# A change to a kernel

A Trainium2 kernel in raw Bass. Each change is traced through the code before it is run; then its result is given, and at the end why.

## The inputs

From the reference program:

~~~python
kernel_name = 'mk_decoder_postln_d4_seqx_r4_2c54ce'
~~~

The reference program's inputs, by name, type and shape:

~~~text
x: float32 [8, 256, 256]
ctx_1024: float32 [8, 120, 256]
fside_SxS2_0: float32 [256, 120]
mask_BxSxS2_ik1: int32 [8, 256, 120]
mask_BxS2_if0: int32 [8, 120]
L0_attn_Wq: float32 [256, 256]
L0_attn_bq: float32 [256]
L0_attn_Wk: float32 [256, 256]
L0_attn_bk: float32 [256]
L0_attn_Wv: float32 [256, 256]
L0_attn_bv: float32 [256]
L0_attn_Wo: float32 [256, 256]
L0_attn_bo: float32 [256]
L0_xattn_Wq: float32 [256, 256]
L0_xattn_bq: float32 [256]
L0_xattn_Wk: float32 [256, 256]
L0_xattn_bk: float32 [256]
L0_xattn_Wv: float32 [256, 256]
L0_xattn_bv: float32 [256]
L0_ffn_Wg: float32 [256, 8]
L0_ffn_W_in: float32 [8, 256, 1024]
L0_ffn_W_out: float32 [8, 512, 256]
L1_attn_w_lqkv: float32 [128, 384]
L1_attn_b_lqkv: float32 [384]
L1_attn_w_gqkv: float32 [128, 384]
L1_attn_b_gqkv: float32 [384]
L1_attn_w_comp: float32 [1024, 256]
L1_attn_b_comp: float32 [256]
L1_attn_w_lproj: float32 [128, 128]
L1_attn_b_lproj: float32 [128]
L1_attn_w_gproj: float32 [128, 128]
L1_attn_b_gproj: float32 [128]
L1_attn_w_gate: float32 [256, 2]
L1_attn_b_gate: float32 [2]
L1_xattn_WQ: float32 [16, 256, 16]
L1_xattn_WK: float32 [16, 256, 16]
L1_xattn_WV: float32 [16, 256, 16]
L1_xattn_WO: float32 [256, 256]
L1_ffn_weight: float32 [256, 256]
L1_ffn_bias: float32 [256]
L2_attn_proj_w: float32 [256, 768]
L2_attn_proj_b: float32 [768]
L2_attn_filter_time: float32 [2, 1, 512, 256]
L2_xattn_Wq: float32 [256, 256]
L2_xattn_bq: float32 [256]
L2_xattn_Wk: float32 [256, 256]
L2_xattn_bk: float32 [256]
L2_xattn_Wv: float32 [256, 256]
L2_xattn_bv: float32 [256]
L2_xattn_random_weights: float32 [256, 256]
L2_xattn_random_bias: float32 [256]
L2_ffn_router_W: float32 [256, 15]
L2_ffn_router_b: float32 [15]
L2_ffn_sW1: float32 [256, 256]
L2_ffn_sb1: float32 [256]
L2_ffn_sW2: float32 [256, 256]
L2_ffn_sb2: float32 [256]
L2_ffn_eW1: float32 [15, 256, 256]
L2_ffn_eb1: float32 [15, 256]
L2_ffn_eW2: float32 [15, 256, 256]
L2_ffn_eb2: float32 [15, 256]
L3_attn_Wq: float32 [256, 256]
L3_attn_bq: float32 [256]
L3_attn_Wk: float32 [256, 256]
L3_attn_bk: float32 [256]
L3_attn_Wv: float32 [256, 2048]
L3_attn_bv: float32 [2048]
L3_attn_gamma: float32 [256]
L3_attn_beta: float32 [256]
L3_xattn_Wq: float32 [256, 256]
L3_xattn_Wk: float32 [256, 256]
L3_xattn_Wv: float32 [256, 256]
L3_xattn_gq: float32 [16]
L3_xattn_bq: float32 [16]
L3_xattn_gk: float32 [16]
L3_xattn_bk: float32 [16]
L3_xattn_Wp: float32 [256, 256]
L3_xattn_bp: float32 [256]
L3_ffn_wqkv: float32 [2, 256, 1536]
L3_ffn_q_scale: float32 [2, 64]
L3_ffn_k_scale: float32 [2, 64]
L3_ffn_wo: float32 [2, 512, 256]
L3_ffn_ln_g: float32 [2, 256]
L3_ffn_ln_b: float32 [2, 256]
L3_ffn_w1: float32 [2, 256, 1364]
L3_ffn_b1: float32 [2, 1364]
L3_ffn_w2: float32 [2, 682, 256]
L3_ffn_b2: float32 [2, 256]
~~~

## The kernel

This version passes the check below. Parts that the changes do not touch are left out, as marked.

~~~python
from contextlib import ExitStack, contextmanager
import numpy as np
import concourse.bass as bass
from concourse import mybir
F32 = mybir.dt.float32
BF16 = mybir.dt.bfloat16
I32 = mybir.dt.int32
U32 = mybir.dt.uint32
ALU = mybir.AluOpType
ACT = mybir.ActivationFunctionType
AX = mybir.AxisListType
P = 128
B, L, D = 8, 256, 256
LC = 120
T = B * L
TILES = T // P
# ... lines 17 to 20 left out
KT = D // P
# ... lines 22 to 27 left out
    S = Names()
    S.x_copied = S.q_stored = sem("x_copied_or_q_stored")
    S.max_done = S.k_normed = sem("max_done_or_k_normed")
    S.probs_done = S.scalar_step = sem("probs_done_or_scalar_step")
    S.out_done = S.x_in_used = sem("out_done_or_x_in_used")
    S.out_stored = S.q_squared = sem("out_stored_or_q_squared")
    S.y_done = S.gate_stored = sem("y_done_or_gate_stored")
    S.residual_done = S.blank_done = sem("residual_done_or_blank_done")
    S.var_done = sem("var_done")
    S.rstd_done = sem("rstd_done")
    S.xT_done = sem("xT_done")
    S.vector_step = S.mu_done = sem("vector_step_or_mu_done")
    S.pool_step = sem("pool_step")
    S.aux_done = S.v_done = sem("aux_done_or_v_done")
    S.aux_stored = S.probsT_done = sem("aux_stored_or_probsT_done")
    S.hid_done = S.slots_loaded_0 = sem("hid_done_or_slots_loaded_0")
    S.hid_stored = S.slots_loaded_1 = sem("hid_stored_or_slots_loaded_1")
    S.x_normed = sem("x_normed")
    S.xT_stored = sem("xT_stored")
    S.stats_done = sem("stats_done")
    S.mean_done = sem("mean_done")
    S.y_added = S.gelu_done = sem("y_added_or_gelu_done")
    S.table_done = S.slots_loaded_2 = S.last_copied = sem("table_done_or_slots_loaded_2_or_last_copied")
    S.slot_done = S.k_stored = sem("slot_done_or_k_stored")
    S.hot_done = S.v_stored = sem("hot_done_or_v_stored")
    S.share_done = S.scores_done = sem("share_done_or_scores_done")
    S.shareT_done = S.oT_done = sem("shareT_done_or_oT_done")
    S.shareT_stored = S.oT_stored = sem("shareT_stored_or_oT_stored")
    S.row_turned = S.outT_stored = sem("row_turned_or_outT_stored")
    S.row_stored = S.out_turned = sem("row_stored_or_out_turned")
    S.inner_done = S.pair0_stored = sem("inner_done_or_pair0_stored")
    S.inner_stored = S.pair1_stored = sem("inner_stored_or_pair1_stored")
    S.back_summed = S.side_added = sem("back_summed_or_side_added")
    S.mid_stored = S.q_done = sem("mid_stored_or_q_done")
    S.mid_turned = S.k_done = sem("mid_turned_or_k_done")
    S.back_loaded_0 = S.sums_done = sem("back_loaded_0_or_sums_done")
    S.back_loaded_1 = S.k_squared = sem("back_loaded_1_or_k_squared")
    S.back_loaded_2 = S.q_summed = sem("back_loaded_2_or_q_summed")
    S.back_loaded_3 = S.k_summed = sem("back_loaded_3_or_k_summed")
    S.row_loaded_0 = S.rq_done = sem("row_loaded_0_or_rq_done")
    S.row_loaded_1 = S.rk_done = sem("row_loaded_1_or_rk_done")
    S.row_loaded_2 = S.q_rotated = sem("row_loaded_2_or_q_rotated")
    S.row_loaded_3 = S.gate_done = sem("row_loaded_3_or_gate_done")
    S.row_loaded_4 = S.xc_stored = sem("row_loaded_4_or_xc_stored")
    S.row_loaded_5 = S.sq_stored = sem("row_loaded_5_or_sq_stored")
    S.row_loaded_6 = S.spread_done = sem("row_loaded_6_or_spread_done")
    S.row_loaded_7 = S.root_done = sem("row_loaded_7_or_root_done")
    S.bias_loaded_0 = S.inverse_done = sem("bias_loaded_0_or_inverse_done")
    S.bias_loaded_1 = S.xc_scaled = sem("bias_loaded_1_or_xc_scaled")
    S.bias_loaded_2 = S.xn_stored = sem("bias_loaded_2_or_xn_stored")
    S.bias_loaded_3 = S.bias_added = sem("bias_loaded_3_or_bias_added")
    S.bias_loaded_4 = sem("bias_loaded_4")
    S.bias_loaded_5 = sem("bias_loaded_5")
    return S, [S.x_copied, S.bias_loaded_5], 52
def signals_of_odd_turns(sem):
    S = Names()
    S.qk_done = S.oT_stored = sem("odd_qk_done_or_oT_stored")
    S.q_stored = S.gk_done = sem("odd_q_stored_or_gk_done")
    S.k_stored = sem("odd_k_stored")
    S.v_done = sem("odd_v_done")
    S.v_stored = sem("odd_v_stored")
    S.scores_done = sem("odd_scores_done")
    S.max_done = S.gk_stored = sem("odd_max_done_or_gk_stored")
    S.probs_done = sem("odd_probs_done")
    S.probsT_done = sem("odd_probsT_done")
    S.probsT_stored = S.hid_done = sem("odd_probsT_stored_or_hid_done")
    S.out_done = sem("odd_out_done")
    S.y_done = sem("odd_y_done")
    S.residual_done = sem("odd_residual_done")
    S.var_done = S.k_normed = sem("odd_var_done_or_k_normed")
    S.rstd_done = S.q_squared = sem("odd_rstd_done_or_q_squared")
    S.xT_done = sem("odd_xT_done")
    S.vector_step = sem("odd_vector_step")
    S.scalar_step = S.back0_stored = sem("odd_scalar_step_or_back0_stored")
    S.pool_step = S.gv_done = sem("odd_pool_step_or_gv_done")
    S.aux_done = S.oT_done = sem("odd_aux_done_or_oT_done")
    S.aux_stored = S.gv_stored = sem("odd_aux_stored_or_gv_stored")
    S.hid_stored = S.back1_stored = sem("odd_hid_stored_or_back1_stored")
    S.x_normed = S.k_squared = sem("odd_x_normed_or_k_squared")
    S.side_added = sem("odd_side_added")
    S.xT_stored = sem("odd_xT_stored")
    S.q_done = S.cg_done = sem("odd_q_done_or_cg_done")
    S.k_done = S.cg_stored = sem("odd_k_done_or_cg_stored")
    S.q_rotated = S.pre_stats = sem("odd_q_rotated_or_pre_stats")
    S.q_turned = S.pre_mean = sem("odd_q_turned_or_pre_mean")
    S.stats_done = S.q_summed = sem("odd_stats_done_or_q_summed")
    S.mean_done = S.k_summed = sem("odd_mean_done_or_k_summed")
    S.y_added = S.rq_done = sem("odd_y_added_or_rq_done")
    S.sums_done = S.rk_done = sem("odd_sums_done_or_rk_done")
    S.spread_done = S.k_straight = sem("odd_spread_done_or_k_straight")
# ... lines 118 to 319 left out
def run_stages(nc, K, first, second, start):
    signals = K.S
    def program_of(a, b, engine):
        later = b(engine)
        for t, _ in enumerate(a(engine)):
# ... lines 325 to 377 left out
def mm(nc, out, pairs):
    for i, (lhsT, rhs) in enumerate(pairs):
        ins = nc.tensor.matmul(out, lhsT, rhs, start=(i == 0), stop=(i == len(pairs) - 1))
    return ins
def keep_busy(nc, K, bank, calls):
    for _ in range(calls):
        nc.tensor.matmul(bank[:, 0:P], K.ident[:], K.ident[:], start=True, stop=True)
# ... lines 385 to 566 left out
def softmax_scalar(nc, a, K, C, b, outT):
    S = K.S
    for u in range(C.units + LAG + 1 + 1):
        if u < C.units:
# ... lines 571 to 574 left out
            for n, (c, w, total) in enumerate(C.rows(u)):
# ... lines 576 to 585 left out
def softmax_vector(nc, v, K, C, b):
# ... lines 587 to 595 left out
    for u in range(C.units + LAG + 3 + 1):
        if u < C.units:
# ... lines 598 to 614 left out
            else:
                for n, (c, w, _) in enumerate(rows):
# ... lines 617 to 1167 left out
        yield
        for t in range(STEPS):
            if (b := at_step(t, 1, B)) is not None:
                store_qk(b)
            if (b := at_step(t - 1, 1, B)) is not None:
                c.exps(a, b)
            if (b := at_step(t - 4, 1, B)) is not None:
                c.store_x(a, b)
            yield
    def vector(v):
        def kept(b):
            nc.vector.tensor_scalar(keep[:, b % 2, :, :], mask[:, 2 * b:2 * b + 2, :], 0.0, None, ALU.not_equal
                                    ).then_inc(S.aux_stored, 1)
        def hide(b):
            v.wait_ge(S.scores_done, b + 1)
            v.wait_ge(S.aux_stored, b + 1)
            v.wait_ge(S.gate_done, b + 1)
            if b >= 2:
                v.wait_ge(S.probs_done, b - 1)
            nc.vector.tensor_tensor(hidden[:, b % 2, :, :],
                                    K.bank[c.SCORES][:, 0:2 * LC].rearrange("p (i k) -> p i k", i=2),
                                    keep[:, b % 2, :, :], ALU.mult).then_inc(S.side_added, 1)
            v.wait_ge(S.side_added, b + 1)
            nc.vector.tensor_tensor(hidden[:, b % 2, :, :], hidden[:, b % 2, :, :], gone[:, b % 2, :, :], ALU.add
                                    ).then_inc(S.hid_stored, 1)
            v.wait_ge(S.hid_stored, b + 1)
            c.maxima(v, b)
        weights_are_in(v, K, 1)
        v.wait_ge(K.mask_loaded, 16)
        yield
        for t in range(STEPS):
            if (b := at_step(t - 2, 1, B)) is not None:
                c.store_probs(v, b)
            if (b := at_step(t - 1, 1, B)) is not None:
                hide(b)
            if (b := at_step(t, 1, B)) is not None:
                if b >= 2:
                    v.wait_ge(S.hid_stored, b - 1)
                kept(b)
            if (b := at_step(t, 1, B)) is not None:
                c.store_values(v, b)
            if (b := at_step(t - 3, 1, B)) is not None:
                c.normalise(v, b)
            if (b := at_step(t - 2, 1, B)) is not None:
                c.residual(v, b)
            yield
    program = Names()
    program.sync, program.gpsimd, program.tensor, program.scalar, program.vector = sync, gpsimd, tensor, scalar, vector
    program.end = A.at
    return program
def linear_and_cross(nc, K):
    earlier = K.S
    first = linear_attention(nc, K)
    K.S_next = signals_after_linear(earlier)
    K.S = K.S_next
    second = cross_attention(nc, K, first, earlier)
    K.S = earlier
    run_stages(nc, K, first, second, 35)
def mixture_top2(nc, K):
    W, S, A = weights_of(K, 2), K.S, Arena(K)
    E, TOP, HT, RINGX, AHEAD = 8, 2, 4, 12, 12
    CAPACITY = -(-2 * T * 5 // (E * 4))
    EACH = CAPACITY // P
    assert CAPACITY == EACH * P
    ALL = TOP * TILES * E
    PARTS = [(e, first, n) for e in range(E) for first, n in ((0, 3), (3, EACH - 3))]
    GROUPED, RING = len(PARTS), 4
    WIDE, SLOTS, FAR = 3 * P, E * EACH, float(2 * TOP * T)
    padded = A(KT, 32)
    lT = A(GROUP)
    prob = A(TILES, E)
    best, where, wheref = A(TILES, 8), A(TILES, 8, dt=U32), A(TILES, 8)
    top, total = A(TILES), A(TILES)
    experts = A(E)
    hot, hot16 = A(TOP, TILES, E), A(TOP, TILES, E, dt=BF16)
    counts, run, keep = A(E, TOP, TILES), A(E, TOP, TILES), A(E, TOP, TILES)
    before16, ones16 = A(P, dt=BF16), A(P, dt=BF16)
    place, none, share = A(TOP, TILES), A(TOP, TILES), A(TOP, TILES)
    high, low, serial = A(TOP, TILES), A(TOP, TILES), A(TOP, TILES)
    numbers, lanes = A(SLOTS), A(P)
# ... lines 1248 to 1254 stand in the diff
    got = [K.weights[:, r * 2 * TOP * D:(r + 1) * 2 * TOP * D] for r in range(4)]
    assert PLACE[2] == 0 and 8 * TOP * D <= HIGH
    flat = "p e c i -> p (e c i)"
    tiles = [(q, i) for q in range(GROUPED) for i in range(PARTS[q][2])]
    tiles_before = [sum(n for _, _, n in PARTS[:q]) for q in range(GROUPED + 1)]
    STEPS = HT * (GROUPED + 2)
    back_loaded = [S.back_loaded_0, S.back_loaded_1, S.back_loaded_2, S.back_loaded_3]
    tokens_listed, backs_listed, low_done, entries_done = (S.slots_loaded_0, S.slots_loaded_1, S.slots_loaded_2,
                                                           S.bias_loaded_4)
    with turn(nc, K) as block:
        @block.sync
        def _(sp):
            follow_weights(sp, K, 2)
            for r in range(RING):
                sp.wait_ge(K.sent_top2[r], 16 * len(range(r, E * EACH, RING)))
            by_token = K.rows_back[0:TOP * T, :].rearrange("(b i p c) d -> b p i (c d)", b=B, i=2, p=P)
            for b in range(B):
                if b >= 4:
                    sp.wait_ge(S.back_summed, b - 3)
                sp.dma_start(got[b % 4].rearrange("p (i c) -> p i c", i=2), by_token[b]
                             ).then_inc(back_loaded[b % 4], 16)
        @block.gpsimd
        def _(p):
            nc.gpsimd.memset(padded, 0.0).then_inc(S.pool_step, 1)
            nc.gpsimd.iota(experts, pattern=[[1, E]], base=0, channel_multiplier=0,
                           allow_small_or_imprecise_dtypes=True)
            nc.gpsimd.memset(ones16, 1.0)
            nc.gpsimd.memset(before16, 1.0).then_inc(S.pool_step, 1)
            nc.gpsimd.memset(keep, 1.0).then_inc(S.pool_step, 1)
            p.wait_ge(S.pool_step, 3)
            nc.gpsimd.affine_select(out=before16, in_=before16, compare_op=ALU.is_gt, fill=0.0, base=0,
                                    pattern=[[1, P]], channel_multiplier=-1)
            nc.gpsimd.memset(keep[:, :, 0, 0:1], 0.0)
            nc.gpsimd.iota(numbers, pattern=[[1, SLOTS]], base=0, channel_multiplier=0,
                           allow_small_or_imprecise_dtypes=True)
            nc.gpsimd.iota(lanes, pattern=[[1, P]], base=0, channel_multiplier=0,
                           allow_small_or_imprecise_dtypes=True)
            for c in range(TOP):
                ins = nc.gpsimd.iota(serial[:, c, :], pattern=[[TOP * P, TILES]], base=c + 1, channel_multiplier=TOP,
                                     allow_small_or_imprecise_dtypes=True)
            ins.then_inc(S.pool_step, 1)
            def gather(j):
                if j >= RINGX:
                    p.wait_ge(S.row_stored, j - RINGX + 1)
                nc.gpsimd.indirect_dma_start(xt[:, j % RINGX, :], None, K.x_routed,
                                             bass.IndirectOffsetOnAxis(ap=token[:, j:j + 1], axis=0),
                                             bounds_check=T - 1, oob_is_err=False).then_inc(K.gathered[j // 2 % (RINGX // 2)], 16)
            p.wait_ge(K.x_routed_stored, 16 * B)
            p.wait_ge(K.back_cleared, 16)
            p.wait_ge(tokens_listed, 1)
            for j in range(AHEAD):
                gather(j)
            p.wait_ge(backs_listed, 1)
            for j in range(SLOTS):
                if j + AHEAD < SLOTS:
                    gather(j + AHEAD)
                r = j % RING
                p.wait_ge(S.out_stored, j + 1)
                nc.gpsimd.indirect_dma_start(K.rows_back, bass.IndirectOffsetOnAxis(ap=back[:, j:j + 1], axis=0), y[:, r, :],
                                             None, bounds_check=TOP * T - 1, oob_is_err=False).then_inc(K.sent_top2[r], 16)
            for b in range(B):
                batch_power(nc, p, K, tail, b)
        @block.tensor
        def _(pe):
            def turn_row(j):
                pe.wait_ge(K.gathered[j // 2 % (RINGX // 2)], 32 * (j // RINGX + 1))
                if j >= 2:
                    pe.wait_ge(S.row_stored, j - 1)
                for k in range(KT):
                    ins = nc.tensor.transpose(K.bank[6 + j % 2][:, k * P:(k + 1) * P], xt[:, j % RINGX, k * P:(k + 1) * P],
                                              K.ident[:])
                ins.then_inc(S.row_turned, 1)
            def hidden(q, m):
                e, _, n = PARTS[q]
                at = HT * q + m
                if m == 0:
                    pe.wait_ge(S.row_stored, tiles_before[q + 1])
                if at >= 2:
                    pe.wait_ge(S.inner_stored, at - 1)
                for part in range(2):
                    c = (part * HT + m) * P
                    ins = mm(nc, K.bank[2 * (at % 2) + part][:, 0:n * P],
                             [(W["w_in"][:, e * KT + k, c:c + P], xT[:, q % 2, k, 0:n * P]) for k in range(KT)])
                ins.then_inc(S.inner_done, 1)
            def outer(j):
                q, i = tiles[j]
                e = PARTS[q][0]
                pe.wait_ge(S.inner_stored, HT * (q + 1))
                if j >= 2:
                    pe.wait_ge(S.out_stored, j - 1)
                mm(nc, K.bank[4 + j % 2][:, 0:D],
                   [(hT[:, q % 2, m, i * P:(i + 1) * P], W["w_out"][:, e * HT + m, :]) for m in range(HT)]
                   ).then_inc(S.out_done, 1)
            def sum_back(b):
                pe.wait_ge(back_loaded[b % 4], 16 * (b // 4 + 1))
                if b >= 4:
                    pe.wait_ge(S.residual_done, b - 3)
                back = got[b % 4].rearrange("p (i c d) -> p i c d", i=2, c=TOP)
                for i in range(2):
                    ins = mm(nc, K.bank[b % 4][:, i * D:(i + 1) * D], [(K.ident[:], back[:, i, c, :]) for c in range(TOP)])
                ins.then_inc(S.back_summed, 1)
            pe.wait_ge(S.gate_stored, 1)
            for g in range(GROUPS):
                ins = mm(nc, K.bank[0][32 * g:32 * g + 32, :],
                         [(padded[:, k, :], K.x_feat[:, k, g * GROUP:(g + 1) * GROUP]) for k in range(KT)])
            ins.then_inc(S.aux_done, 1)
            pe.wait_ge(S.aux_stored, 1)
# ... lines 1362 to 1381 stand in the diff
                q, m = divmod(t, HT)
                if q < GROUPED:
                    hidden(q, m)
                if 1 <= q <= GROUPED and m < PARTS[q - 1][2]:
                    outer(tiles_before[q - 1] + m)
# ... lines 1387 to 1392 stand in the diff
                if b >= 3:
                    if b >= 5:
                        pe.wait_ge(S.xT_stored, b - 4)
                    batch_turn(nc, pe, K, b - 3, 6 + (b - 3) % 2)
        @block.scalar
        def _(a):
            def store_row(j):
                q, i = tiles[j]
                a.wait_ge(S.row_turned, j + 1)
                if i == 0 and q >= 2:
                    a.wait_ge(S.inner_done, HT * (q - 1))
                nc.scalar.copy(xT[:, q % 2, :, i * P:(i + 1) * P],
                               K.bank[6 + j % 2][:, 0:D].rearrange("p (k t) -> p k t", k=KT)).then_inc(S.row_stored, 1)
            def gelus(q, m):
                n, at = PARTS[q][2] * P, HT * q + m
                a.wait_ge(S.inner_done, at + 1)
                if at >= 2:
                    a.wait_ge(S.inner_stored, at - 1)
                nc.scalar.activation(gelu[:, at % 2, 0:n], K.bank[2 * (at % 2)][:, 0:n], ACT.Gelu).then_inc(S.gelu_done, 1)
            a.wait_ge(S.max_done, 1)
            nc.scalar.activation(prob, prob, ACT.Exp).then_inc(S.probs_done, 1)
            for j in range(PARTS[0][2]):
                store_row(j)
            for t in range(HT * GROUPED):
                q, m = divmod(t, HT)
                gelus(q, m)
                if q + 1 < GROUPED and 1 <= m <= PARTS[q + 1][2]:
                    store_row(tiles_before[q + 1] + m - 1)
            for b in range(B):
                batch_store(nc.scalar.copy, a, K, b, 6 + b % 2)
        @block.vector
        def _(v):
            then = Chain(v, S.vector_step)
            weights_are_in(v, K, 2)
            v.wait_ge(S.pool_step, 1)
            nc.vector.tensor_copy(padded[:, :, 0:E], W["wg"]).then_inc(S.gate_stored, 1)
            v.wait_ge(S.aux_done, 1)
            nc.vector.tensor_copy(lT, K.bank[0][:, :]).then_inc(S.aux_stored, 1)
            v.wait_ge(S.aux_done, 2)
            logits = K.bank[1][:, :].rearrange("p (j g e) -> p g j e", j=GT, g=GROUPS)[:, :, :, 0:E]
            by_group = lambda x: x.rearrange("p (g j) e -> p g j e", g=GROUPS)
            then(nc.vector.tensor_reduce(top.rearrange("p (g j) -> p g j", g=GROUPS), logits, AX.X, ALU.max))
            nc.vector.tensor_tensor(by_group(prob), logits,
                                    top.rearrange("p (g j) -> p g j", g=GROUPS).unsqueeze(3).broadcast_to(
                                        [P, GROUPS, GT, E]), ALU.subtract).then_inc(S.max_done, 1)
            v.wait_ge(S.probs_done, 1)
            then(nc.vector.tensor_reduce(total, prob, AX.X, ALU.add))
            then(nc.vector.reciprocal(total, total))
            then(nc.vector.tensor_tensor(prob, prob, spread(total, E), ALU.mult))
            for i in range(TILES):
                ins = nc.vector.max(best[:, i, :], prob[:, i, :])
            then(ins)
            for i in range(TILES):
                ins = nc.vector.max_index(where[:, i, :], best[:, i, :], prob[:, i, :])
            then(ins)
            then(nc.vector.tensor_copy(wheref, where))
            v.wait_ge(S.pool_step, 4)
            for c in range(TOP):
                ins = nc.vector.tensor_tensor(hot[:, c, :, :], experts.unsqueeze(1).broadcast_to([P, TILES, E]),
                                              wheref[:, :, c:c + 1].broadcast_to([P, TILES, E]), ALU.is_equal)
            then(ins)
            nc.vector.tensor_copy(hot16, hot).then_inc(S.hot_done, 1)
            v.wait_ge(S.aux_done, 3)
            by_tile = "p (c i e) -> p e c i"
            then(nc.vector.tensor_copy(counts, K.bank[3][:, 0:ALL].rearrange(by_tile, c=TOP, i=TILES)))
            then(nc.vector.tensor_tensor_scan(run.rearrange(flat), keep.rearrange(flat), counts.rearrange(flat),
                                              0.0, ALU.mult, ALU.add))
            then(nc.vector.tensor_tensor(run, run, counts, ALU.subtract))
            then(nc.vector.tensor_tensor(run, K.bank[2][:, 0:ALL].rearrange(by_tile, c=TOP, i=TILES), run, ALU.add))
            for c in range(TOP):
                ins = nc.vector.tensor_tensor(hot[:, c, :, :], hot[:, c, :, :],
                                              run[:, :, c, :].rearrange("p e i -> p i e"), ALU.mult)
            then(ins)
            then(nc.vector.tensor_reduce(place, hot, AX.X, ALU.add))
            by_rank = lambda x: x[:, :, 0:TOP].rearrange("p i c -> p c i")
            then(nc.vector.tensor_scalar(none, place, float(CAPACITY), None, ALU.is_lt))
            then(nc.vector.tensor_tensor(share, none, by_rank(best), ALU.mult))
            then(nc.vector.tensor_tensor(total, share[:, 0, :], share[:, 1, :], ALU.add))
            then(nc.vector.tensor_scalar(total, total, 1e-9, None, ALU.max))
            then(nc.vector.reciprocal(total, total))
            then(nc.vector.tensor_tensor(share, share, total.unsqueeze(1).broadcast_to([P, TOP, TILES]), ALU.mult))
            far = float(2 * E * CAPACITY)
            then(nc.vector.tensor_scalar(none, none, -far, far, ALU.mult, ALU.add))
            then(nc.vector.tensor_tensor(place, place, none, ALU.add))
            then(nc.vector.scalar_tensor_tensor(out=place, in0=by_rank(wheref), scalar=float(CAPACITY), in1=place,
                                                op0=ALU.mult, op1=ALU.add))
            then(nc.vector.tensor_scalar(high, place, 1.0 / P, 0.5 / P - 0.5, ALU.mult, ALU.add))
            then(nc.vector.tensor_scalar(high, high, ROUND, None, ALU.add))
            then(nc.vector.tensor_scalar(high, high, ROUND, None, ALU.subtract))
# ... lines 1482 to 1510 stand in the diff
                if m == 0 and q >= 2:
                    v.wait_ge(S.out_done, tiles_before[q - 1])
                nc.vector.tensor_tensor(hT[:, q % 2, m, 0:n], K.bank[2 * (at % 2) + 1][:, 0:n], gelu[:, at % 2, 0:n],
                                        ALU.mult).then_inc(S.inner_stored, 1)
            def store_out(j):
                v.wait_ge(S.out_done, j + 1)
                if j >= RING:
                    v.wait_ge(K.sent_top2[j % RING], 16 * (j // RING))
                nc.vector.tensor_scalar(y[:, j % RING, :], K.bank[4 + j % 2][:, 0:D], listed[:, 1, j:j + 1], None,
                                        ALU.mult).then_inc(S.out_stored, 1)
            def add_back(b):
                x2 = K.x_tok[:, 2 * b:2 * b + 2, :]
                v.wait_ge(S.back_summed, b + 1)
                nc.vector.tensor_tensor(x2, x2, K.bank[b % 4][:, :].rearrange("p (i d) -> p i d", i=2), ALU.add
                                        ).then_inc(S.residual_done, 1)
            for t in range(STEPS):
                q, m = divmod(t, HT)
                if q < GROUPED:
                    store_inner(q, m)
                if 1 <= q <= GROUPED and m < PARTS[q - 1][2]:
                    store_out(tiles_before[q - 1] + m)
            for b in range(B + 1):
                if b < B:
                    add_back(b)
                    batch_statistics(nc, v, K, tail, b)
                if b:
                    batch_normalise(nc, v, K, tail, b - 1)
def causal_masks(nc, p, K, masks):
    for m, _ in masks:
        nc.gpsimd.memset(m, 0.0).then_inc(K.S.pool_step, 1)
    p.wait_ge(K.S.pool_step, len(masks))
    for m, kind in masks:
        sign = -1 if kind == "recent" else 1
        ins = nc.gpsimd.affine_select(out=m, in_=m, compare_op=ALU.is_ge, fill=MASKED, base=0,
                                      pattern=[[-sign, P]], channel_multiplier=sign)
        ins.then_inc(K.S.pool_step, 1)
    p.wait_ge(K.S.pool_step, 2 * len(masks))
    for m, kind in masks:
        if kind == "paired":
            nc.gpsimd.affine_select(out=m[:, 0:P // 2], in_=m[:, 0:P // 2], compare_op=ALU.is_gt, fill=MASKED,
                                    base=P // 2, pattern=[[0, P // 2]], channel_multiplier=-1)
def local_global_attention(nc, K):
    W, S, A = weights_of(K, 3), K.S, Arena(K)
    H, HD = 8, 16
    SPAN, LEAD = 12, 4
    UNITS, QUADS, EVENTS = GROUPS * SPAN, GROUPS * SPAN // 2, GROUPS * 3
    STEPS = (GROUPS - 1) * SPAN + 29
    SM, TB, X, YA, YV, YX = (0, 1), (2, 3), 4, 5, 6, 7
    qT, kz = A(2, L), A(2, 2, L)
    gq, gkz, cg = A(P), A(2, P), A(P)
    vh, gvh = A(2, 2, H, 32), A(H, 32)
    probs, probsT = A(3, 2, 3 * P), A(2, 2, 3 * P)
    low, outT, o, den = A(2, 2, 2), A(2, L), A(2, 2, P), A(2, 2, 4)
    oT, ogT = A(2, L), A(P, 4)
    both, junk = A(2, 2, D), A(D)
    logit, top, gate, total = A(GT, 2), A(GT), A(GT, 2), A(GT)
    hide, parity, qk_bias = A(4 * P), A(2), A(6)
    tail = tail_buffers2(A)
    def batch_of_unit(u):
        g, r = divmod(u, SPAN)
        return 2 * g + r // 4 if r < 8 else None
    def blocks(u):
        if batch_of_unit(u) is None:
            return ((0, 0, P, 3 * P),)
        return ((0, 0, P, 0), (1, P, 2 * P, P))
    def heads(u):
        m = u % 4
        return [4 * (m // 2) + m % 2 + 2 * s for s in range(2)]
    def units_through(b):
        return SPAN * (b // 2) + 4 * (b % 2) + 4
    def locals_in(e):
        return e - e // 3
    with turn(nc, K) as block:
        @block.sync
        def _(sp):
            follow_weights(sp, K, 3)
            fill = K.rows_in.rearrange("(n p) c -> p n c", p=P)
            for k in range(KT):
                sp.dma_start(fill[:, :, k * P:(k + 1) * P], K.ident[:].unsqueeze(1).broadcast_to([P, 62, P])
                             ).then_inc(K.rows_cleared, 16)
# ... lines 1591 to 1611 left out
        def _(pe):
# ... lines 1613 to 1649 left out
            def scores(u):
# ... lines 1651 to 1659 left out
                for i, at, width, _ in blocks(u):
                    for s, h in enumerate(heads(u)):
# ... lines 1662 to 1680 left out
            def products(u):
# ... lines 1682 to 1690 left out
                for i in range(1 if b is None else 2):
                    for s, h in enumerate(heads(u)):
# ... lines 1693 to 1741 left out
            for t in range(STEPS):
                keep_busy(nc, K, K.bank[X], {0: 4, 4: 5}.get(t, 0))
# ... lines 1744 to 1995 left out
def side_attention(nc, K):
    W, S, A = weights_of(K, 4), K.S, Arena(K)
    H, HD = 16, 16
    QUADS, LEAD, RING = 4, 4, 4
# ... lines 2000 to 2012 left out
    with turn(nc, K) as block:
# ... lines 2014 to 2034 left out
        def _(pe):
# ... lines 2036 to 2086 left out
            for t in range(STEPS):
                keep_busy(nc, K, K.bank[Z], {0: 4, 1: 3, 2: 4}.get(t, 0))
# ... lines 2089 to 2115 left out
        def _(a):
# ... lines 2117 to 2126 left out
            def store_probs(u):
                if u >= 2:
                    a.wait_ge(S.out_done, u - 1)
                for r, stored in enumerate((S.pair0_stored, S.pair1_stored)):
# ... lines 2131 to 2611 left out
def random_feature_attention(nc, K, first, earlier, ahead):
# ... lines 2613 to 2635 left out
    def tensor(pe):
        weights_are_in(pe, K, 7)
        pe.wait_ge(earlier.q_stored, 3 * B)
        for n, w in enumerate((W["wq"], W["wk"])):
# ... lines 2640 to 2784 left out
def mixture_top3(nc, K):
    W, S, A = weights_of(K, 8), K.S, Arena(K)
    E, TOP, ROW = 15, 3, 258
    ALL = TOP * TILES * E
    TILED = (TOP * T - E) // P + E
    RING, ROWS, SETS, REGS = 4, 8, 6, 8
# ... lines 2791 to 2796 left out
    xt, xT, hT, y = A(ROWS, ROW), A(2, KT, P), A(2, KT, P), A(RING, D)
    hid = A(2, GROUP)
    mid = hid[:, 0, :].rearrange("p (n d) -> p n d", n=2)
    lT = xT.rearrange("p n k t -> p (n k t)")
    tail = tail_buffers2(A)
    prob, share, seen = A(TILES, E), A(TILES, 16), A(TILES, E)
# ... lines 2803 to 2824 left out
    with turn(nc, K) as block:
        @block.sync
        def _(sp):
# ... lines 2828 to 2832 left out
            def load_rows(j):
                if j >= ROWS:
                    sp.wait_ge(K.sent[(j - ROWS) % RING], 16 * ((j - ROWS) // RING + 1))
                sp.dma_start(xt[:, j % ROWS, :], K.rows_in[j * P:(j + 1) * P, :]).then_inc(row_loaded[j % ROWS], 16)
# ... lines 2837 to 2867 left out
        def _(p):
# ... lines 2869 to 2876 left out
            nc.gpsimd.memset(share[:, :, E:E + 1], 1.0)
# ... lines 2878 to 2899 left out
            for j in range(TILED):
                r = j % RING
                p.wait_ge(S.out_stored, j + 1)
                to = xt[:, j % ROWS, D + 1:D + 2].bitcast(U32)
# ... lines 2904 to 2908 left out
        def _(pe):
# ... lines 2910 to 2930 left out
            for n, (at, w) in enumerate(((0, half), (half, ALL - half))):
# ... lines 2932 to 2935 left out
            for n in range(GROUPS):
                if n:
                    pe.wait_ge(S.shareT_stored, n)
                for i in range(GT):
                    ins = nc.tensor.transpose(K.bank[0][0:16, i * P:(i + 1) * P], share[:, n * GT + i, :], K.ident[:])
# ... lines 2941 to 2959 left out
            def turn_row(j):
# ... lines 2961 to 2963 left out
                for k in range(KT):
                    ins = nc.tensor.transpose(K.bank[j % 2][:, k * P:(k + 1) * P], xt[:, j % ROWS, k * P:(k + 1) * P],
                                              K.ident[:])
                ins.then_inc(S.row_turned, 1)
            def inner(j, e):
# ... lines 2969 to 2971 left out
                mm(nc, K.bank[2 + j % 2][:, 0:D],
                   [(xT[:, j % 2, k, :], W["w1"][:, bass.ds(2 * e + k, 1), :].rearrange("p o c -> p (o c)"))
# ... lines 2974 to 2982 left out
            def outer(j, e):
# ... lines 2984 to 2986 left out
                mm(nc, K.bank[4 + j % 2][:, 0:D],
                   [(hT[:, j % 2, m, :], W["w2"][:, bass.ds(2 * e + m, 1), :].rearrange("p o c -> p (o c)"))
# ... lines 2989 to 2993 left out
            keep_busy(nc, K, K.bank[0], 10)
            owners = [pe.alloc_register(f"owner{n}") for n in range(2 * REGS)]
            of = {}
            for t in range(TILED + 3):
                if t < TILED:
                    turn_row(t)
                if t % REGS == 1 and t <= TILED:
# ... lines 3001 to 3003 left out
                    for i in range(n):
                        of[t - 1 + i] = pe.snap(owners[at + i], min_val=0, max_val=E - 1)
                if 1 <= t <= TILED:
                    inner(t - 1, of[t - 1])
                if 2 <= t <= TILED + 1:
                    turn_mid(t - 2)
                if 3 <= t:
                    outer(t - 3, of[t - 3])
# ... lines 3012 to 3028 left out
        def _(a):
# ... lines 3030 to 3047 left out
            def rectify(j):
# ... lines 3049 to 3052 left out
                for m in range(2):
                    ins = nc.scalar.activation(hT[:, j % 2, m, :], K.bank[6 + j % 2][:, m * P:(m + 1) * P], ACT.Relu,
# ... lines 3055 to 3064 left out
        def _(v):
# ... lines 3066 to 3096 left out
            nc.vector.tensor_tensor(share[:, :, 0:E], seen, prob, ALU.mult).then_inc(S.share_done, 1)
# ... lines 3098 to 3141 left out
            def store_row(j):
# ... lines 3143 to 3145 left out
                nc.vector.tensor_copy(xT[:, j % 2, :, :].rearrange("p k t -> p (k t)"), K.bank[j % 2][:, 0:D]
                                      ).then_inc(S.row_stored, 1)
            def store_out(j):
# ... lines 3149 to 3151 left out
                nc.vector.tensor_scalar(y[:, j % RING, :], K.bank[4 + j % 2][:, 0:D], xt[:, j % ROWS, D:D + 1], None,
# ... lines 3153 to 3170 left out
def grouped_attention(nc, K):
# ... lines 3172 to 3192 left out
    turn_at = {use: n for n, use in enumerate(uses)}
    def heads(u):
        return [2 * (u % PAIRS) + s for s in range(2)]
    with turn(nc, K) as block:
# ... lines 3197 to 3219 left out
        def _(pe):
# ... lines 3221 to 3253 left out
            def scores(u):
# ... lines 3255 to 3260 left out
                for i in range(2):
                    for s, h in enumerate(heads(u)):
# ... lines 3263 to 3277 left out
            def products(u):
# ... lines 3279 to 3285 left out
                for k in range(2):
                    for s, h in enumerate(heads(u)):
# ... lines 3288 to 3298 left out
            for n, w in enumerate((W["gamma"], W["beta"])):
# ... lines 3300 to 3303 left out
            for t in range(STEPS):
                keep_busy(nc, K, K.bank[0], {2: 10, 3: 5, 4: 6, 5: 4, BACK + 26: 16, BACK + 30: 20}.get(t, 0))
# ... lines 3306 to 3324 left out
        def _(a):
# ... lines 3326 to 3345 left out
            def exps(u):
# ... lines 3347 to 3352 left out
                for s, h in enumerate(heads(u)):
# ... lines 3354 to 3483 left out
def sigmoid_attention(nc, K):
# ... lines 3485 to 3500 left out
    for t in range(STEPS):
        for at, kind in enumerate(("q", "kv", "q turned", "k turned")):
            if (b := at_step(t - at - 4 * (at // 2), QUADS, B)) is not None:
                uses.append((kind, b))
    turn_at = {use: n for n, use in enumerate(uses)}
    def by_head(x):
        return x.rearrange("p i (h d) -> p (i h) d", h=H)
    with turn(nc, K) as block:
# ... lines 3509 to 3529 left out
        def _(pe):
# ... lines 3531 to 3542 left out
            def project_kv(b):
# ... lines 3544 to 3546 left out
                for n, w in enumerate((wk, W["wv"])):
# ... lines 3548 to 3600 left out
            for t in range(STEPS):
                keep_busy(nc, K, K.bank[Z if t < LEAD + 1 else 0],
# ... lines 3603 to 3666 left out
        def _(v):
# ... lines 3668 to 3736 left out
            for n, w in enumerate((W["gq"], W["bq"])):
# ... lines 3738 to 3779 left out
def local_attention(nc, K, W, layer):
# ... lines 3781 to 3810 left out
    with turn(nc, K) as block:
# ... lines 3812 to 3841 left out
        def _(pe):
# ... lines 3843 to 3924 left out
            for t in range(STEPS):
                keep_busy(nc, K, K.bank[X], {0: 7, 2: 8, 3: 3}.get(t, 0))
# ... lines 3927 to 4020 left out
        def _(v):
# ... lines 4022 to 4026 left out
            for n, s in ((0, W["qs"]), (2, W["ks"])):
                scale = s[:, layer:layer + 1, :]
                nc.vector.tensor_tensor(rot[:, :, n, :], tables[:, :, n, :], scale.broadcast_to([P, 2, HD]), ALU.mult)
                for to, of in ((0, 32), (32, 0)):
                    ins = nc.vector.tensor_tensor(rot[:, :, n + 1, to:to + 32], tables[:, :, n + 1, to:to + 32],
                                                  scale[:, :, of:of + 32].broadcast_to([P, 2, 32]), ALU.mult)
# ... lines 4033 to 4132 left out
def local_ffn(nc, K, W, layer, last):
    S, A = K.S, Arena(K)
    HT, LEAD, RING = 6, 6, 4
# ... lines 4136 to 4150 left out
    with turn(nc, K) as block:
# ... lines 4152 to 4183 left out
        def _(pe):
# ... lines 4185 to 4233 left out
            for t in range(STEPS):
                if (b := at_step(t, HT, B)) is not None:
                    mean(b)
                keep_busy(nc, K, K.bank[Y], {0: 4, 2: 6, LEAD: 15}.get(t, 0))
# ... lines 4238 to 4554 left out
~~~

## The check

Each version is built for the chip and then run in the instruction-level simulator with its race detector on. The run must end, and the outputs must be finite and agree with the reference within bounds. A version can fail by a data race, a semaphore race, a deadlock, NaN or inf, wrong values, a read of memory that it has not written, or a refusal by the build. The simulator fills memory that was never written with NaN and refuses most reads of bytes that still belong to an earlier tile.

## Change 1, to the kernel above

~~~diff
--- before.py
+++ after.py
@@ -1248,7 +1248,7 @@
     listed, token, back, gates = A(2, SLOTS), A(SLOTS, dt=U32), A(SLOTS, dt=U32), A(SLOTS)
     tail = tail_buffers2(A)
     at = A.at
-    in_high, entries, in_low = A(TOP, TILES, SLOTS), A(TOP, TILES, 2, SLOTS), A(TOP, TILES, P)
+    in_high, entries, in_low = A(TOP, TILES, SLOTS), A(2, TOP, TILES, SLOTS), A(TOP, TILES, P)
     A.at = at
     xt, xT, hT = A(RINGX, D), A(2, KT, WIDE), A(2, HT, WIDE)
     gelu, y = A(2, WIDE), A(RING, D)
@@ -1362,20 +1362,22 @@
             for j in range(GT):
                 ins = nc.tensor.transpose(K.bank[1][:, j * P:(j + 1) * P], lT[:, j * P:(j + 1) * P], K.ident[:])
             ins.then_inc(S.aux_done, 1)
+            keep_busy(nc, K, K.bank[0], 11)
             pe.wait_ge(S.hot_done, 1)
             pe.wait_ge(S.pool_step, 4)
             hot_all = hot16.rearrange("p c i e -> p (c i e)")
             mm(nc, K.bank[3][:, 0:ALL], [(ones16, hot_all)])
             mm(nc, K.bank[2][:, 0:ALL], [(before16, hot_all)]).then_inc(S.aux_done, 1)
-            pe.wait_ge(entries_done, 1)
-            for c in range(TOP):
-                for i in range(TILES):
-                    pe.wait_ge(low_done, 4 * c + i // 4 + 1)
-                    ins = nc.tensor.matmul(K.bank[5][:, 0:2 * SLOTS], in_low[:, c, i, :],
-                                           entries[:, c, i, :, :].rearrange("p n s -> p (n s)"),
-                                           start=c == 0 and i == 0, stop=c == TOP - 1 and i == TILES - 1)
-            ins.then_inc(S.aux_done, 1)
-            keep_busy(nc, K, K.bank[0], 12)
+            keep_busy(nc, K, K.bank[0], 20)
+            for n in range(2):
+                pe.wait_ge(entries_done, n + 1)
+                for c in range(TOP):
+                    for i in range(TILES):
+                        if n == 0:
+                            pe.wait_ge(low_done, 4 * c + i // 4 + 1)
+                        ins = nc.tensor.matmul(K.bank[4 + n][:, 0:SLOTS], in_low[:, c, i, :], entries[:, n, c, i, :],
+                                               start=c == 0 and i == 0, stop=c == TOP - 1 and i == TILES - 1)
+                ins.then_inc(S.aux_done, 1)
             for j in range(PARTS[0][2]):
                 turn_row(j)
             for t in range(STEPS):
@@ -1387,6 +1389,7 @@
                 if q + 1 < GROUPED and 1 <= m <= PARTS[q + 1][2]:
                     turn_row(tiles_before[q + 1] + m - 1)
             pe.wait_ge(S.out_stored, len(tiles))
+            keep_busy(nc, K, K.bank[0], 22)
             for b in range(B + 3):
                 if b < B:
                     sum_back(b)
@@ -1482,29 +1485,30 @@
             then(nc.vector.scalar_tensor_tensor(out=low, in0=high, scalar=-float(P), in1=place, op0=ALU.mult, op1=ALU.add))
             wide = [P, TOP * TILES, SLOTS]
             of = lambda x: x.rearrange("p c i -> p (c i)").unsqueeze(2)
-            each = entries.rearrange("p c i n s -> p (c i) n s")
+            each = lambda n: entries[:, n, :, :, :].rearrange("p c i s -> p (c i) s")
+            all_high = in_high.rearrange("p c i s -> p (c i) s")
             then(nc.vector.tensor_tensor(in_high.rearrange("p c i s -> p (c i) s"), numbers.unsqueeze(1).broadcast_to(wide),
                                          of(high).broadcast_to(wide), ALU.is_equal))
-            for n, value in enumerate((serial, share)):
-                ins = nc.vector.tensor_tensor(each[:, :, n, :], in_high.rearrange("p c i s -> p (c i) s"),
-                                              of(value).broadcast_to(wide), ALU.mult)
-            ins.then_inc(entries_done, 1)
+            nc.vector.tensor_tensor(each(0), all_high, of(serial).broadcast_to(wide), ALU.mult).then_inc(entries_done, 1)
             for c in range(TOP):
                 for i in range(0, TILES, 4):
                     nc.vector.tensor_tensor(in_low[:, c, i:i + 4, :], lanes.unsqueeze(1).broadcast_to([P, 4, P]),
                                             low[:, c, i:i + 4].unsqueeze(2).broadcast_to([P, 4, P]), ALU.is_equal
                                             ).then_inc(low_done, 1)
             v.wait_ge(S.aux_done, 4)
-            then(nc.vector.tensor_copy(listed.rearrange("p n s -> p (n s)"), K.bank[5][:, 0:2 * SLOTS]))
+            then(nc.vector.tensor_copy(listed[:, 0, :], K.bank[4][:, 0:SLOTS]))
             entry, number = listed[:, 0, :], gates
             then(nc.vector.tensor_scalar(number, entry, 0.5, -0.75, ALU.mult, ALU.add))
             then(nc.vector.tensor_scalar(number, number, ROUND, None, ALU.add))
             then(nc.vector.tensor_scalar(number, number, ROUND, 0.0, ALU.subtract, ALU.max))
             nc.vector.tensor_copy(token, number).then_inc(tokens_listed, 1)
+            nc.vector.tensor_tensor(each(1), all_high, of(share).broadcast_to(wide), ALU.mult).then_inc(entries_done, 1)
             v.wait_ge(tokens_listed, 1)
             then(nc.vector.tensor_scalar(number, entry, 0.5, FAR, ALU.is_lt, ALU.mult))
             then(nc.vector.scalar_tensor_tensor(out=number, in0=entry, scalar=-1.0, in1=number, op0=ALU.add, op1=ALU.add))
             nc.vector.tensor_copy(back, number).then_inc(backs_listed, 1)
+            v.wait_ge(S.aux_done, 5)
+            then(nc.vector.tensor_copy(listed[:, 1, :], K.bank[5][:, 0:SLOTS]))
             def store_inner(q, m):
                 n, at = PARTS[q][2] * P, HT * q + m
                 v.wait_ge(S.gelu_done, at + 1)
~~~

### Trace

1. The diff, hunk by hunk.
 - Allocation: `entries` goes from `A(TOP, TILES, 2, SLOTS)` to `A(2, TOP, TILES, SLOTS)`. It sits between `in_high` and `in_low`, in the part of the arena that `A.at = at` hands again to `xt`, `xT`, `hT`, `gelu`, `y`.
 - PE: `keep_busy` of 11 calls on bank 0 after the logit transposes and 20 calls after the count matmuls; the 12 calls are removed. The list matmul becomes two passes, n=0 into bank 4 and n=1 into bank 5, waiting `entries_done` at n+1, each incrementing `aux_done`.
 - PE: `keep_busy` of 22 on bank 0 before the sum-back loop.
 - Vector: `each(0)` is made before the `in_low` pieces and `each(1)` after the increment of `tokens_listed`; `listed` is copied in two halves, after `aux_done` 4 and 5.

2. Sizes. `CAPACITY` = ceil(2*2048*5/32) = 640, `EACH` = 5, `SLOTS` = 40, `TILES` = 16, `TOP` = 2. `entries` holds 2*2*16*40 = 2560 elements per partition in both versions, so the arena does not grow. `entries[:, n, c, i, :]` is `[P, 40]` and the output `K.bank[4 + n][:, 0:SLOTS]` is `[P, 40]`, within one bank. `entries[:, n, :, :, :].rearrange("p c i s -> p (c i) s")` gives `[P, 32, 40]`, which equals `wide`. The shapes close.

3. Does the busy work on bank 0 hit a reader? The first batch comes after `pe.wait_ge(S.aux_stored, 1)`, which the vector copy `lT, K.bank[0]` increments, so that read is complete. The second batch has no reader of bank 0 either, since the counts use banks 3 and 2. The next bank 0 writer is `hidden(0, 0)` on the same PE, and the Trainium skill's PSUM page states that matmuls complete in program order. The third batch follows `pe.wait_ge(S.out_stored, len(tiles))`: the last `store_out` comes from `outer`, which waited for `inner_stored`, and vector's inner product waited for `gelu_done`. All reads of bank 0 by the activation are therefore done. This closes.

4. Semaphore counts. `aux_done`: 1 (padded logits), 2 (transposes), 3 (counts), 4 (n=0), 5 (n=1). Vector waits 1, 2, 3, 4, 5 in that order. `entries_done`: 1 after `each(0)`, 2 after `each(1)`, both from vector. PE waits 1, then 2. `low_done` runs to 8 and PE waits 4*c + i//4 + 1, at most 4+3+1 = 8, in pass 0. Pass 1 reads the same `in_low`, already waited for. The counts agree.

5. Is there a cycle? Vector waits for `aux_done` 4, which needs only `entries_done` 1 and `low_done` 8, both incremented earlier by vector. It then increments `tokens_listed` and `entries_done` 2. PE pass 1 runs and gives `aux_done` 5, for which vector waits after `backs_listed`. GpSimd waits for `tokens_listed` 1 and `backs_listed` 1, neither of which depends on GpSimd past that point. No cycle.

6. Banks 4 and 5 against `outer`. `outer(0)` writes bank 4 with no wait on `out_stored`, but it waits `inner_stored` 4, which vector gives in `store_inner`, after both `listed` copies in its program. Each copy is wrapped in `then`, whose definition is left out; it is given a semaphore for the vector chain. `outer(1)` into bank 5 is covered alike. Each pass has `start` on its first matmul in its own bank, so neither clears the other's bits. This closes.

7. The overlay. Offsets are counted in fp32 elements from `at`:
 - `in_high`: 2*16*40 = 1280, at 0..1280.
 - `entries`: n=0 at 1280..2560, n=1 at 2560..3840.
 - `in_low`: 2*16*128 = 4096, at 3840..7936.
 After the reset, `xt` is `A(RINGX, D)` = 12*256 = 3072, at 0..3072, then `xT` at 3072..4608 and `hT` at 4608..7680. Slots 0..4 of `xt` are exactly `in_high`, and slots 10 and 11 (2560..3072) lie in `entries[1]`. Any allocator padding would not move the start of `xt` away from the start of `in_high`.

8. When may `xt` first be written? GpSimd: `p.wait_ge(tokens_listed, 1)` and then `for j in range(AHEAD): gather(j)` with `AHEAD` = 12. For j < `RINGX` = 12 there is no wait on `row_stored`. The other waits, `x_routed_stored` and `back_cleared`, concern DRAM filled earlier. All twelve slots may be written as soon as `tokens_listed` is 1.

9. Who still uses those bytes then? In the earlier order `tokens_listed` came after `aux_done` 4, when the single list matmul had consumed all of `entries` and vector had consumed `in_high`. In the new order:
 `nc.vector.tensor_copy(token, number).then_inc(tokens_listed, 1)`
 `nc.vector.tensor_tensor(each(1), all_high, of(share).broadcast_to(wide), ALU.mult).then_inc(entries_done, 1)`
 The second line reads `all_high` (0..1280) and writes `each(1)` (2560..3840) after the release. `gather(0)` writes 0..256, which is part of `in_high`, and `gather(10)` writes 2560..2816, which is part of `entries[1]`.

10. Does anything order them? The increment of `tokens_listed` hangs on the token copy, and vector's next instruction raises only `entries_done`, which GpSimd never waits on. GpSimd's next wait, `backs_listed` 1, stands after the twelve gathers. PE's pass 1 reads `entries[:, 1]` after `entries_done` 2, also with no link to the gathers. The DMA's first-byte latency may let vector finish first in time, but that is no ordering; on the semaphores the accesses are concurrent. Both the read of `in_high` and the write and later PE reads of `entries[1]` conflict with gather writes.

11. The remaining overlays. `xT` at 3072..4608 covers the end of `entries[1]` and the start of `in_low`. It is written by `store_row` after `row_turned`, which PE increments after pass 1, so it is ordered. `hT` is written by vector after `aux_done` 5. Only `xt` is exposed.

12. Forecast. Banks, counts and shapes hold. The certain fault is that twelve gathers released by `tokens_listed` overwrite `in_high` and part of `entries[1]` while vector's second product and PE's second pass use them, unordered on every schedule. A race detector should report this at the first gathers; wrong shares would be only a possible consequence if timing were adverse. A data race is expected.

Verdict before the run: it fails with a data race (chance of passing: 4 in 100).

### Result

The version failed with a data race.

~~~text
RaceCondition: Single-core race (core 0)
WRITE(work) without proper synchronization with prior op READ(work) which is DVE instruction #442, but this WRITE is only synchronized with DVE instructions through #441. The current op is SDMA packets on SWDGE queue 0 (qPoolDynamic) engines 0,1,2,3,4,5,6,7,8,9,10,11,12,13,14,15 (#0 on engine 0).
Prior Instruction I-4641 : DVE TensorTensor out=[dt.float32@work_set+5568:[[14544, 128], [1, 1280]]] in=[dt.float32@work_set+3008:[[14544, 128], [1, 1280]], dt.float32@work_set+2472:[[14544, 128], [1, 32], [0, 40]]] op=AluOpType.mult  update:S[bias_loaded_4]++1
Current Instruction I-2902 :  PL DMACopy out=[dt.float32@work_set+3008:[[14544, 128], [1, 256]]] in=[dt.float32@x_routed_set:[[256, 2048], [1, 256]], dt.uint32@work_set+2848:[[14544, 128], [1, 1]], R[Pool_val_2047_2900]] queue=qPoolDynamic mode=Copy oob_is_err=False cce_op=AluOpType.bypass single_packet=False ant_dge_precooked=False  update:S[gathered_0]+=16
~~~

## Trying a fix

Step 9 found this: DVE #442 is the `each(1)` product, reading `work_set+3008` (`in_high`); the unsynchronized write is `gather(0)`. Its output at +5568 is where `xt` slot 10 starts. Slots 0 to 4 need `entries_done` 2; slots 10 and 11 need `aux_done` 5.

~~~diff
--- before.py
+++ after.py
@@ -1303,5 +1303,8 @@
             p.wait_ge(K.back_cleared, 16)
             p.wait_ge(tokens_listed, 1)
+            p.wait_ge(entries_done, 2)
             for j in range(AHEAD):
+                if j == 2 * TOP * TILES * SLOTS // D:
+                    p.wait_ge(S.aux_done, 5)
                 gather(j)
             p.wait_ge(backs_listed, 1)
~~~

`entries_done` 2 orders all gathers after the product. The index formula gives 2560 // 256 = 10, so `aux_done` 5 orders slots 10 and 11 after PE's second pass. Slots 5 to 9 remain covered through `aux_done` 4 and `tokens_listed`. Neither new wait depends on a gather, so no cycle arises, and no space is added. The remaining risk is a second fault in the split passes or busy matmuls, which the recount did not find. Chance of passing: 91 in 100.

The patched version passed the check.

The passing run confirms that the two waits cure the fault; the patched version was not run on a chip. "Its output at +5568" belongs to the `each(1)` product, not to `gather(0)`. No run tested either wait alone. The first gathers give up their overlap with that product, and slots 10 and 11 theirs with the second list pass. Slots 5 to 9 need neither wait, but stand behind the first in GpSimd's order.

## Why change 1 failed

A semaphore wait covers only what is ordered before the increment it counts, as the code and the message show. Before the change, both products and the single list pass preceded `tokens_listed`, so one wait protected every byte that `xt` overlays.

A chip could be harmed too (not run): nothing ordered the DMA and the engine, and the Trainium skill's overview calls unsynchronised access to the same memory a real hazard. Gathered rows read as `in_high` could corrupt the shares.

The trace in hindsight. The forecast was right, and steps 7 to 10 decided it. Step 7's base for `xt` rested on the left-out `Arena`, and its padding remark was a guess; the message settles the base. Step 6 leaned on the left-out `Chain`, which the message does not test, though the patched version passed with those lines unchanged. The message does not name step 9's second conflict, slots 10 and 11 over `entries[1]`; the patched version orders it with `aux_done` 5, but no run tested that wait alone. Step 11 does not list `gelu`, which by the same count lies over the last 256 elements of `in_low`; it is ordered too, since its first write waits for `inner_done`, which PE raises after both list passes.

To carry over. When work is moved behind a semaphore increment that releases another queue, list every buffer overlaid on what that queue then writes, and check that the moved reads and writes either do not touch those bytes or are ordered before that queue's writes, by a further wait or by an increment placed after them.
